# A change to a kernel

A Trainium2 kernel in raw Bass. Each change is traced through the code before it is run; then its result is given, and at the end why.

## The inputs

The reference program's inputs, by name, type and shape:

~~~text
x: float32 [3125, 256]
src: int32 [50000]
dst: int32 [50000]
edge_attr_2: float32 [50000, 2]
L0_gnn_W_forward: float32 [64, 256]
L0_gnn_W_reverse: float32 [64, 256]
L0_gnn_attn_forward: float32 [1, 4, 64]
L0_mix_Wq: float32 [4, 256, 256]
L0_mix_Wk: float32 [4, 256, 256]
L0_mix_Wv: float32 [4, 256, 256]
L0_mix_Wo: float32 [4, 256, 256]
L0_mix_bo: float32 [4, 256]
L0_mix_ln1_g: float32 [4, 256]
L0_mix_ln1_b: float32 [4, 256]
L0_mix_W1: float32 [4, 256, 1024]
L0_mix_b1: float32 [4, 1024]
L0_mix_W2: float32 [4, 1024, 256]
L0_mix_b2: float32 [4, 256]
L0_mix_ln2_g: float32 [4, 256]
L0_mix_ln2_b: float32 [4, 256]
L0_ffn_gate_w: float32 [256, 8]
L0_ffn_gate_b: float32 [8]
L0_ffn_W1: float32 [8, 256, 512]
L0_ffn_b1: float32 [8, 512]
L0_ffn_W2: float32 [8, 512, 256]
L0_ffn_b2: float32 [8, 256]
L1_gnn_weight: float32 [512, 256]
L1_gnn_bias: float32 [256]
L1_mix_w_qkv: float32 [256, 768]
L1_mix_b_qkv: float32 [768]
L1_mix_kln_g: float32 [32]
L1_mix_kln_b: float32 [32]
L1_mix_vln_g: float32 [32]
L1_mix_vln_b: float32 [32]
L1_mix_w1: float32 [256, 256]
L1_mix_b1: float32 [256]
L1_mix_w2: float32 [256, 256]
L1_mix_b2: float32 [256]
L1_ffn_Wr: float32 [256, 8]
L1_ffn_br: float32 [8]
L1_ffn_W1: float32 [8, 256, 256]
L1_ffn_b1: float32 [8, 256]
L1_ffn_g1: float32 [8, 256]
L1_ffn_be1: float32 [8, 256]
L1_ffn_m1: float32 [8, 256]
L1_ffn_v1: float32 [8, 256]
L1_ffn_W2: float32 [8, 256, 256]
L1_ffn_b2: float32 [8, 256]
L1_ffn_g2: float32 [8, 256]
L1_ffn_be2: float32 [8, 256]
L1_ffn_m2: float32 [8, 256]
L1_ffn_v2: float32 [8, 256]
L1_ffn_Wo: float32 [8, 256, 256]
L1_ffn_bo: float32 [8, 256]
~~~

## The kernel

This version passes the check below. Parts that the changes do not touch are left out, as marked.

~~~python
from contextlib import ExitStack, contextmanager
import concourse.bass as bass
from concourse import mybir
F32 = mybir.dt.float32
R32 = mybir.dt.float32r
I32 = mybir.dt.int32
ALU = mybir.AluOpType
ACT = mybir.ActivationFunctionType
AX = mybir.AxisListType
P = 128
D = 256
H = D // P
N = 3125
TP = 125
NT = N // TP
GT = 5
NG = NT // GT
# ... lines 18 to 20 left out
NCH = 400
RW = 100
RR = NCH // RW
CG = 10
NCG = NCH // CG
GC = CG // 2
PR = CG // 2
NPR = NCH // 2
W = 48
WS = 128
# ... lines 31 to 66 left out
FT = FF // P
NE = 8
MT = 4
# ... lines 70 to 76 stand in the diff
T_MOE = T_MIX + NL * T_LAYER
T_L1 = T_MOE + NT
T_FFN1 = T_L1 + NT
# ... lines 80 to 89 left out
Q_ROWS = Q_MOE + NG
Q_L1 = Q_ROWS + NG
Q_FFN1 = Q_L1 + NG
# ... lines 93 to 98 left out
def gps_kernel(nc, a, out, stop=99, dbg=None):
    with ExitStack() as ctx:
        build(nc, ctx, a, out, stop, dbg)
def build(nc, ctx, a, out, stop, dbg):
    def sem(name):
        return ctx.enter_context(nc.semaphore(name))
    def sb(name, shape, dt=F32, scope=ctx):
        return scope.enter_context(nc.sbuf_tensor(name, shape, dt))
    def dram(name, shape, dt=F32):
        return nc.dram_tensor(name, shape, dt).ap()
    table0 = dram("table0", (N, TW))
    table1 = dram("table1", (N, D))
# ... lines 111 to 114 left out
    iota_i = sb("iota_i", [P, WS], I32)
    iota = sb("iota", [P, WS])
    z = sb("z", [TP, NT, D])
    srcT = sb("srcT", [P, NCH + 2 * CG], I32)
    relT = sb("relT", [P, NCH + UC])
    restT = sb("restT", [P, NCH])
    base_i = sb("base_i", [1, NPR], I32)
    rest_i = sb("rest_i", [1, 1], I32)
# ... lines 123 to 128 left out
    hn = sb("hn", [TP, GT, D])
# ... lines 130 to 132 left out
    pa = ctx.enter_context(nc.psum_tensor("pa", [P, 3, 512], F32))
    pb = ctx.enter_context(nc.psum_tensor("pb", [P, 2, 512], F32))
    pt = ctx.enter_context(nc.psum_tensor("pt", [P, 2, 512], F32))
    pg = ctx.enter_context(nc.psum_tensor("pg", [P, 1, 512], F32))
    sg = ExitStack()
# ... lines 138 to 143 left out
    idx = sb("idx", [P, 2, GC], I32, sg)
# ... lines 145 to 167 left out
    s1.close()
    s3 = ExitStack()
# ... lines 170 to 174 left out
    oh = sb("oh", [P, 2, CG, W], F32, s3)
# ... lines 176 to 180 left out
    s3.close()
    s5 = ExitStack()
    qv = sb("qv", [TP, NT, QW], F32, s5)
    s5k = ExitStack()
    kk = sb("kk", [TP, NT, D], F32, s5k)
    s5k.close()
# ... lines 187 to 189 left out
    s5w = ExitStack()
    wqkv = [sb(f"wqkv{k}", [P, H, 3 * D], R32, s5w) for k in range(2)]
    s5w.close()
# ... lines 193 to 205 left out
    s5b = ExitStack()
    bqkv = sb("bqkv", [TP, 3 * D], F32, s5b)
    s5b.close()
# ... lines 209 to 214 left out
    s5.close()
    sg.close()
    s6 = ExitStack()
    xT = [sb(f"xT{k}", [P, NG, H, GT * TS], R32, s6) for k in range(2)]
    lg = sb("lg", [TP, NT, NE], F32, s6)
    lgm = sb("lgm", [TP, NT], F32, s6)
    lgb = sb("lgb", [TP, NE], F32, s6)
    gwf = sb("gwf", [P, H, NE], F32, s6)
# ... lines 223 to 229 stand in the diff
    cmp = sb("cmp", [TP, 2, NT, NE, NE], F32, s6a)
    rank = sb("rank", [TP, NT, NE], F32, s6a)
    eraw = sb("eraw", [P, 2, 2, 4 * D], F32, s6a)
    ew = [sb(f"ew{k}", [P, 2, 2, 4 * D], R32, s6a) for k in range(2)]
# ... lines 234 to 246 stand in the diff
    kvw = [sb(f"kvw{k}", [P, H, 2, D], R32, s7k) for k in range(2)]
    s7k.close()
    rw = [sb(f"rw{k}", [P, H, D], R32, s7) for k in range(2)]
# ... lines 250 to 253 left out
    lnkv = sb("lnkv", [TP, 2, 2, AD], F32, s7)
    kv = sb("kv", [TP, GT, 2, D], F32, s7)
# ... lines 256 to 261 stand in the diff
    kva = sb("kva", [P, H, P], F32, s7)
    rwf = sb("rwf", [P, H, D], F32, s7)
# ... lines 264 to 266 left out
    s7.close()
    s8 = ExitStack()
# ... lines 269 to 272 left out
    s8.close()
    s78.close()
    s9 = ExitStack()
# ... lines 276 to 281 left out
    s9.close()
    s6.close()
    wbank = [pa[:, 0], pa[:, 1], pa[:, 2], pb[:, 0], pb[:, 1]]
    kv_banks = [pg[:, 0], pb[:, 1]]
    ret_banks = [pg[:, 0], pt[:, 0]]
    s = {}
    for n in ("stage x_ld edge_ld w_ld const pool_w act_w dve_w dve_go act_go pe_go "
              "mvr sdr hn_ready t_ps t_hi t_lo y_ps y_used row_st "
              "idx_ready settle_DVE settle_PE settle_Pool settle_SP settle_Activation idx_used gat0 gat1 gat_used msg_ready msg_st0 msg_st1 "
              "msg_ld0 msg_ld1 msg_used wm_ready win_ps win_used "
              "acc_cp g_ps g_used out_st "
              "up_ps gf_done f_hi f_lo act_used raw_ld0 raw_ld1 raw_used par_ld par_used act5 pe5 dve5 ks_ready ks_used q_ready q_exp "
# ... lines 294 to 300 stand in the diff
    xg = a["x"].rearrange("(g t p) d -> g p t d", g=NG, p=TP)
    og = out.rearrange("(g t p) d -> g p t d", g=NG, p=TP)
# ... lines 303 to 305 left out
    def settle(eng):
        eng.sem_inc(s["settle_" + eng.engine.name], 1)
# ... lines 308 to 313 left out
    def rest_flag(eng):
        return eng.value_load(rest_i[0:1, 0:1], min_val=0, max_val=1)
    @block.sync
    def _(sp):
# ... lines 318 to 337 left out
        with sp.Fori(0, NG) as g:
            sp.wait_ge(s["y_used"], g * GT + GT + 3)
            sp.dma_start(t0[bass.ds(g, 1)].rearrange("o p t c -> p (o t) c"), trow[:, :, :]).then_inc(s["row_st"], 16)
# ... lines 341 to 344 left out
        def store_messages(first):
            with sp.Fori(0, NG) as i:
                for b in range(2):
                    sp.wait_ge(s["msg_ready"], (first + i) * 2 + (b + 2))
                    sp.dma_start(spill[bass.ds(first + i, 1)].rearrange("o p c -> p (o c)")[:, b * GC * MF:(b + 1) * GC * MF],
                                 m2[:, b].rearrange("p c f -> p (c f)")).then_inc(s[f"msg_st{b}"], 16)
        with sp.Fori(0, NL) as l:
            def of(name):
                return a["L0_mix_" + name][bass.ds(l, 1)]
# ... lines 354 to 385 left out
        with sp.Fori(0, NCG // 2) as i:
            for b in range(2):
                sp.wait_ge(s["msg_used"], i * 2 + b + 1)
                sp.dma_start(msg[:, b].rearrange("p c f -> p (c f)"),
                             spill[bass.ds(i * 2 + b, 1)].rearrange("o p c -> p (o c)")).then_inc(s[f"msg_ld{b}"], 16)
        with sp.If(rest_flag(sp) == 1):
            sp.wait_ge(s["msg_used"], NCG + 2)
            with sp.Fori(0, NCG) as n:
                sp.wait_ge(s["ra_used"], n + 1)
                sp.dma_start(msg[:, 0].rearrange("p c f -> p (c f)"),
                             spill[bass.ds(n, 1)].rearrange("o p c -> p (o c)")).then_inc(s["ra_ld"], 16)
# ... lines 397 to 404 left out
        sp.dma_start(be_[:, :], a["L0_ffn_b2"]).then_inc(s["p6_ld"], 16)
        with sp.Fori(0, NE // 2) as ep:
            for b in range(2):
# ... lines 408 to 410 left out
                sp.dma_start(eraw[:, b, 0, :].rearrange("p (h n) -> p h n", h=H),
                             a["L0_ffn_W1"][bass.ds(e, 1)].rearrange("o (h p) n -> p (o h) n", p=P)).then_inc(s[f"e_ld{b}"], 16)
                sp.dma_start(eraw[:, b, 1, :].rearrange("p (c n) -> p c n", n=D),
                             a["L0_ffn_W2"][bass.ds(e, 1)].rearrange("o (c p) n -> p (o c) n", p=P)).then_inc(s[f"e_ld{b}"], 16)
                sp.dma_start(eb1[:, b, :], a["L0_ffn_b1"][bass.ds(e, 1)].rearrange("o (c p) -> p (o c)", p=P),
# ... lines 416 to 422 left out
        with sp.Fori(0, NG) as g:
            sp.wait_ge(s["rows_ready"], g + 1)
            sp.dma_start(t1[bass.ds(g, 1)].rearrange("o p t c -> p (o t) c"), kv[:, :, 0, :]).then_inc(s["t1_st"], 16)
        def p7(out_, in_, slow=False):
            sp.dma_start(out_, in_, allow_slow_non_contiguous=slow).then_inc(s["p7_ld"], 16)
        p7(qw[:, :, :], a["L1_mix_w_qkv"].rearrange("(h p) n -> p h n", p=P))
        p7(bkv[:, :], a["L1_mix_b_qkv"].rearrange("(o n) -> o n", o=1).to_broadcast([TP, 3 * D]))
        for h in range(AH):
            p7(bq[h % 4 * AD:h % 4 * AD + AD, h // 4:h // 4 + 1],
               a["L1_mix_b_qkv"][h * 3 * AD:h * 3 * AD + AD].rearrange("(p o) -> p o", o=1), True)
# ... lines 433 to 439 stand in the diff
        p7(bsum[:, 0, :], a["L1_mix_b2"].rearrange("(o n) -> o n", o=1).to_broadcast([TP, D]))
        p7(bsum[:, 1, :], a["L1_gnn_bias"].rearrange("(o n) -> o n", o=1).to_broadcast([TP, D]))
# ... lines 442 to 451 left out
        p9(be_[:, :], a["L1_ffn_bo"])
# ... lines 453 to 455 left out
        with sp.Fori(0, NE // 2) as ep:
            for b in range(2):
                e = ep * 2 + b
                sp.wait_ge(s["f_split"], e + 1)
                for k, name in enumerate(("W1", "W2", "Wo")):
                    sp.dma_start(fraw[:, b, k * H:(k + 1) * H, :],
                                 a["L1_ffn_" + name][bass.ds(e, 1)].rearrange("o (h p) n -> p (o h) n", p=P)).then_inc(s[f"f_ld{b}"], 16)
# ... lines 463 to 468 left out
    def _(pool):
# ... lines 470 to 492 left out
        def fetch(slot, b):
            pool.wait_ge(s["idx_ready"], slot * 2 + (b + 1))
            settle(pool)
# ... lines 496 to 501 left out
        with pool.Fori(1, NCG) as slot:
            for b in range(2):
                fetch(slot, b)
# ... lines 505 to 511 left out
        def keep_tiles(t0, g):
            pool.wait_ge(s["t_lo"], t0 + (GT + 2))
            for k in range(2):
                nc.gpsimd.tensor_copy(xT[k][:, bass.ds(g, 1)].rearrange("p o h c -> p (o h) c"),
                                      hT[k][:, :, :, :].rearrange("p h t c -> p h (t c)")).then_inc(s["xT_ready"], 1)
        def split_expert(raw_, halves, loaded, value, used, used_value, raw_used, ready):
            pool.wait_ge(loaded, value)
            pool.wait_ge(used, used_value)
            settle(pool)
# ... lines 521 to 542 left out
            return
        me(nc.gpsimd.memset(acc1[:, :, :], 0.0))
        me.join(pool)
# ... lines 546 to 552 stand in the diff
                for c in range(UC):
                    pool.indirect_dma_start(out=x_rows[:, b, c, :], out_offset=None, in_=table1,
# ... lines 555 to 565 stand in the diff
                pool.wait_ge(s["rb_in"], n + 1)
                settle(pool)
                for c in range(UC):
                    pool.indirect_dma_start(out=x_rows[:, 0, c, :], out_offset=None, in_=table1,
                                            in_offset=bass.IndirectOffsetOnAxis(ap=idx1[:, 0, c:c + 1], axis=0)
# ... lines 571 to 584 left out
    def _(pe):
# ... lines 586 to 595 left out
        def y_product(y, k, j, rhs, cols=D, free=1):
            pe.wait_ge(s["y_used"], y + free)
            for h in range(H):
                last = hi_lo_products(pa[0:TP, k, 0:cols], lambda l: hT[l][:, h, j, 0:TP],
                                      lambda r: rhs(r, h), h == 0, h == H - 1)
            last.then_inc(s["y_ps"], 1)
# ... lines 602 to 626 left out
        with pe.Fori(0, NG) as g:
            for j in range(GT):
                transposes(g * GT + j, j, hn[:, j])
# ... lines 630 to 638 left out
        def down(F, f, tiles, rhs, first, last):
            pe.wait_ge(s["f_lo"], F + 3)
            for i in range(tiles):
                mm = hi_lo_products(pa[0:TP, i, 0:D], lambda l: act_[l][:, f % 4, i * TS:i * TS + TP], rhs, first, last)
                if last and i < tiles - 1:
                    mm.then_inc(s["y_ps"], 1)
# ... lines 645 to 649 left out
        with pe.Fori(0, NL) as l:
# ... lines 651 to 684 left out
            with pe.Fori(0, NG) as g:
# ... lines 686 to 694 left out
                pe.nop().then_inc(s["y_ps"], 2)
# ... lines 696 to 705 left out
            with pe.Fori(0, NG) as g:
                Tq, Yq, Fg = T + NT + g * (2 * GT), Y + (3 * NT + 2 * NG) + g * (2 * GT), F + g * (2 * FT)
                for j in range(GT):
                    transposes(Tq + j, j, hn[:, j])
# ... lines 710 to 712 left out
                for j in range(GT):
                    transposes(Tq + GT + j, j, hn[:, j])
                wait_tile(Tq + 2 * GT - 1)
                units = [(u, f) for u in range(2) for f in range(FT)]
                for n, (u, f) in enumerate(units):
                    if n == 0:
                        up(Fg, 0, SUB[0][1] * TS, lambda l_, k: w1[l_][:, k, 0:P], lambda r, k: tiles_of(0, k, r))
                    if n + 1 < len(units):
                        u1, f1 = units[n + 1]
# ... lines 722 to 732 left out
        with pe.Fori(0, NCG // 2) as i:
            for b in range(2):
                pe.wait_ge(s["wm_ready"], i * 2 + b + 1)
                for q in range(PR):
                    pe.wait_ge(s["win_used"], (i * 2 + b) * PR + (q + 1))
                    o = wbank[q][:, 0:3 * W].rearrange("p (k n) -> p k n", k=3)
# ... lines 739 to 742 left out
                    last.then_inc(s["win_ps"], 1)
        with pe.If(rest_flag(pe) == 1):
            pe.wait_ge(s["win_used"], NPR + PR)
# ... lines 746 to 754 left out
        for t in range(NT):
            if t >= 2:
                pe.wait_ge(s["g_used"], t - 1)
            for k in range(2):
                nc.tensor.transpose(pa[0:TP, t % 2, k * P:(k + 1) * P], acc[:, k, t * TP:(t + 1) * TP], ident[:, :])
            nc.tensor.transpose(pa[0:TP, t % 2, 2 * P:2 * P + MH + 1], acc[0:MH + 1, 2, t * TP:(t + 1) * TP],
# ... lines 761 to 764 left out
        def gates(t0, y0):
            with pe.Fori(0, NG) as g:
                for j in range(GT):
                    transposes(g * GT + (t0 + j), j, hn[:, j])
# ... lines 769 to 771 left out
        def bias_terms(y0, n0):
            with pe.Fori(0, NG) as g:
                pe.wait_ge(s["cw_go"], g * 2 + (n0 + 1))
                for j in range(GT):
                    last = nc.tensor.transpose(pb[0:NE, j // 4, j % 4 * P:j % 4 * P + TP], cws[:, j, :], ident[0:TP, 0:TP])
                last.then_inc(s["lg_go"], 1)
# ... lines 778 to 784 stand in the diff
                         first * TS:(first + n) * TS].rearrange("p o c -> p (o c)")
        pe.wait_ge(s["const"], 5)
# ... lines 787 to 795 left out
        def expert_group(e, b, g, nxt):
            units = [(u, f) for u in range(2) for f in range(MT)]
            for n, (u, f) in enumerate(units):
                if n + 1 < len(units):
                    expert_up(e, b, g, *units[n + 1])
# ... lines 801 to 814 left out
            expert_pair(ep, False)
        expert_pair(NE // 2 - 1, True)
# ... lines 817 to 845 stand in the diff
                    last = nc.tensor.matmul(pb[:, 0, h * P:(h + 1) * P], kv[:, j, 0, h * P:(h + 1) * P], kv[:, j, 1, h * P:(h + 1) * P],
                                            start=j == 0, stop=j == GT - 1)
# ... lines 848 to 853 left out
        for h in range(H):
            for k in range(H):
                nc.tensor.matmul(pa[:, k, h * P:(h + 1) * P], qT[:, h, k * P:(k + 1) * P], kva[:, h, :], start=True, stop=True)
        for h in range(H):
            last = nc.tensor.matmul(pa[:, 2, h:h + 1], kva[:, h, :], bq[:, h:h + 1], start=True, stop=True)
# ... lines 859 to 861 left out
        with pe.Fori(0, NG) as g:
            for u in range(2):
                F = (g * 2 + u) * 4 + F_RET
# ... lines 865 to 883 stand in the diff
                for c in range(UC):
                    pe.wait_ge(s["rb_oh"], w * UC + (c + 1))
                    for h in range(H):
                        last = nc.tensor.matmul(pb[:, h, 0:WS], x_rows[:, 0, c, h * P:(h + 1) * P], ohs1[:, :],
                                                start=c == 0, stop=c == UC - 1)
                    last.then_inc(s["rb_mm"], 1)
            pe.wait_ge(s["rb_sum"], 1)
        for t in range(NT):
            pe.wait_ge(s["y_used"], Y_AGG + t + 2)
            for h in range(H):
# ... lines 894 to 900 stand in the diff
        if stop < 9:
            return
# ... lines 903 to 918 left out
        def unit_d(b, u, Fb, y):
# ... lines 920 to 922 left out
            for i in range(tiles):
                for k in range(H):
                    mm = hi_lo_products(pa[0:TP, i, 0:D], lambda l: act9[l][:, 4 + k, i * TS:i * TS + TP],
                                        lambda r: fw[r][:, b, 2 * H + k, :], k == 0, k == H - 1)
                if i < tiles - 1:
                    mm.then_inc(s["y_ps"], 1)
# ... lines 929 to 957 left out
    def _(act):
# ... lines 959 to 961 left out
        def upper(t, j, y, F=None, kept=None):
            act.wait_ge(s["t_ps"], t + 1 + GT)
            if y is not None:
                act.wait_ge(s["y_ps"], y)
# ... lines 966 to 989 left out
        with act.Fori(0, NL) as l:
# ... lines 991 to 1002 left out
            def q_exp(g):
                act.wait_ge(s["q_ready"], l * NG + g + 1)
                nc.scalar.activation(hn[:, :, :], hn[:, :, :], ACT.Exp, scale=A_SCALE).then_inc(s["q_exp"], 1)
# ... lines 1006 to 1067 left out
        for t in range(NT):
# ... lines 1069 to 1071 left out
            nc.scalar.activation(hn[:, 0, :], g1[:, t, :], ACT.Square, accum_out=ss[:, t:t + 1]).then_inc(s["act9"], 1)
# ... lines 1073 to 1083 left out
        def hidden9(F, f, slot, n, bias, scale, free):
# ... lines 1085 to 1090 left out
            nc.scalar.activation(act9[0][:, slot, 0:n], gf[:, f % 2, 0:n], ACT.Copy).then_inc(s["f_hi"], 1)
# ... lines 1092 to 1128 left out
    def _(dve):
        me = Tally(s["dve_w"])
        def norm_stats(t0, src):
            dve.wait_ge(s["hn_ready"], t0 + 1)
            settle(dve)
            for j in range(GT):
                me(nc.vector.bn_stats(st6[:, j, :], src(j)))
            me.join(dve)
            settle(dve)
            for j in range(GT):
                me(nc.vector.bn_aggr(mv[:, j, :], st6[:, j, :]))
            me.join(dve)
            nc.vector.tensor_scalar(ve[:, :], mv[:, :, 1], EPS, None, ALU.add).then_inc(s["mvr"], 1)
        def norm_apply(q, t0, src):
            dve.wait_ge(s["sdr"], q + 1)
            me.link(dve, nc.vector.reciprocal(rstd[:, :], sd[:, :]))
            for j in range(GT):
                dve.wait_ge(s["t_ps"], t0 + j + 1)
                nc.vector.tensor_scalar(hn[:, j, :], src(j), mv[:, j, 0:1], rstd[:, j:j + 1],
                                        ALU.subtract, ALU.mult).then_inc(s["hn_ready"], 1)
        def norm(q, t0, src):
            norm_stats(t0, src)
            norm_apply(q, t0, src)
# ... lines 1152 to 1199 left out
        for r in range(RR):
# ... lines 1201 to 1207 left out
            nc.vector.tensor_copy(base_i[:, r // 2:NPR:RR // 2], pb[0:1, 1, P:P + RW]).then_inc(s["dve_go"], 1)
# ... lines 1209 to 1212 left out
        with loop(dve, NG, (me, 3 * GT + 1)) as g:
# ... lines 1214 to 1220 left out
            for j in range(GT):
                dve.wait_ge(s["y_ps"], g * GT + j + 1)
                nc.vector.tensor_copy(trow[:, j, :], pa[0:TP, j % 3, 0:TW]).then_inc(s["y_used"], 1)
        stage_end(dve, 1)
        def zt(t, n=1):
            part = z[:, t:t + n, :] if isinstance(t, int) else z[:, bass.ds(t, n), :]
            return part.rearrange("p o d -> p (o d)") if n == 1 else part
# ... lines 1228 to 1234 left out
        def add_y(y, k, out_ap, in_ap, F=None):
            if F is None:
                dve.wait_ge(s["y_ps"], y + 1)
            else:
                dve.wait_ge(s["act_used"], F + 5)
                dve.nop().then_inc(s["y_ps"], 1)
            nc.vector.tensor_tensor(out_ap, pa[0:TP, k, 0:D], in_ap, ALU.add).then_inc(s["y_used"], 1)
        def split(out_, in_, scale=None):
            if scale is None:
                me.link(dve, nc.vector.tensor_copy(out_[0], in_))
                me(nc.vector.tensor_tensor(out_[1], in_, out_[0], ALU.subtract))
            else:
                me.link(dve, nc.vector.tensor_scalar(out_[0], in_, scale, None, ALU.mult))
                me(nc.vector.scalar_tensor_tensor(out_[1], in_, scale, out_[0], ALU.mult, ALU.subtract))
        def messages(slot, parts=(0, 1)):
            for b in parts:
                n = slot * 2 + b
                dve.wait_ge(s[f"gat{b}"], slot * (16 * GC) + 16 * GC)
                dve.wait_ge(s[f"msg_st{b}"], slot * 16 + 16)
# ... lines 1254 to 1261 left out
                nc.vector.tensor_copy(idx[:, b, :], srcT[:, bass.ds((n + 2) * GC, GC)]).then_inc(s["idx_ready"], 1)
# ... lines 1263 to 1268 left out
        for b in range(2):
            nc.vector.tensor_copy(idx[:, b, :], srcT[:, b * GC:(b + 1) * GC]).then_inc(s["idx_ready"], 1)
# ... lines 1271 to 1276 left out
        with loop(dve, NL, (me, 33 + NG * (PER_G1 + PER_G3))) as l:
# ... lines 1278 to 1293 left out
            def qkv_group(g, ahead):
                for j in range(GT):
                    lower(T + g * GT + j, j)
                for j in range(GT):
                    for k in range(3):
# ... lines 1299 to 1306 left out
                        dve.wait_ge(s["y_ps"], Y + (g * GT + j) * 3 + k + 1)
# ... lines 1308 to 1340 left out
            with loop(dve, NG, (me, 1)) as g:
# ... lines 1342 to 1345 left out
                dve.wait_ge(s["y_ps"], Y + 3 * NT + g * 2 + 2)
# ... lines 1347 to 1443 left out
        dve.nop().then_inc(s["win_used"], PR)
# ... lines 1445 to 1450 left out
        def add_windows(n):
            starts = [dve.value_load(base_i[0:1, bass.ds(n * PR + q, 1)], min_val=0, max_val=N - 1) for q in range(PR)]
            for q, at in enumerate(starts):
                dve.wait_ge(s["win_ps"], n * PR + (q + 1))
                dve.wait_ge(s["win_used"], n * PR + (q + PR))
                nc.vector.tensor_tensor(acc[:, :, bass.ds(at, W)], acc[:, :, bass.ds(at, W)],
                                        wbank[q][:, 0:3 * W].rearrange("p (k n) -> p k n", k=3), ALU.add).then_inc(s["win_used"], 1)
# ... lines 1458 to 1470 left out
        def rest_one_hots(k, column, nodes, one_hot, free, ready):
            dve.wait_ge(free, k + 1)
            settle(dve)
            nc.vector.tensor_tensor(one_hot[:, :], nodes[:, :], restT[:, bass.ds(column, 1)].to_broadcast([P, WS]),
                                    ALU.is_equal).then_inc(ready, 1)
        with dve.If(rest_flag(dve) == 1):
# ... lines 1477 to 1479 left out
            with loop(dve, NCG, (mr, 3 + 4 * NW)) as n:
                dve.wait_ge(s["ra_ld"], n * 16 + 16)
                dve.wait_ge(s["ra_mm"], n * (NW * CG) + 1)
                settle(dve)
                mr(nc.vector.tensor_copy(iow[:, :], iota[:, :]))
                mr(nc.vector.tensor_tensor(wm[:, 0], msg[:, 0].unsqueeze(2).to_broadcast([P, CG, MH, MF]),
                                           ex[:, bass.ds(n * CG, CG), 0:MH].unsqueeze(3).to_broadcast([P, CG, MH, MF]), ALU.mult))
                mr(nc.vector.tensor_copy(ex_s[:, 0], ex[:, bass.ds(n * CG, CG), :]))
                mr.join(dve)
                dve.nop().then_inc(s["ra_used"], 1)
                with loop(dve, NW, (mr, 4)) as w:
# ... lines 1491 to 1493 left out
                    settle(dve)
                    for k, ps in enumerate((pb[:, 0, 0:WS], pb[:, 1, 0:WS], pg[:, 0, 0:WS])):
                        rows_ = MH + 1 if k == 2 else P
                        at = acc[0:rows_, k, bass.ds(w * WS, WS)]
                        mr(nc.vector.tensor_tensor(at, at, ps[0:rows_], ALU.add))
# ... lines 1499 to 1503 left out
        for t in range(NT):
            dve.wait_ge(s["g_ps"], t + 1)
            ps = pa[0:TP, t % 2]
# ... lines 1507 to 1518 left out
        def gate_logits(q0, t0, y0):
            with loop(dve, NG, (me, 2 * GT + 1)) as g:
                norm(g + q0, g * GT + t0, lambda j: zt(g * GT + j))
                for j in range(GT):
                    lower(g * GT + (t0 + j), j)
                for j in range(GT):
                    dve.wait_ge(s["y_ps"], g * GT + (y0 + j + 1))
                    nc.vector.tensor_tensor(lg[:, bass.ds(g * GT + j, 1), :].rearrange("p o e -> p (o e)"),
                                            pa[0:TP, j % 3, 0:NE], lgb[:, :], ALU.add).then_inc(s["y_used"], 1)
# ... lines 1528 to 1536 left out
        def bias_sums(y0, cw0, lg0):
            with dve.Fori(0, NG) as g:
                nc.vector.tensor_copy(cws[:, :, :], lg[:, bass.ds(g * GT, GT), :]).then_inc(s["cw_go"], 1)
# ... lines 1540 to 1548 stand in the diff
                    add_y(g * GT + (y0 + j), j % 3, zt(g * GT + j), zt(g * GT + j))
        def weights_of(e, g, y):
            dve.wait_ge(s["y_used"], y + 3)
            settle(dve)
            nc.vector.tensor_copy(cwg[:, 0, :], lg[:, bass.ds(g * GT, GT), bass.ds(e, 1)].rearrange("p t o -> p (t o)")).then_inc(s["cwg_in"], 1)
        def add_weighted(y, k, j, t, done=None):
            if done is None:
                dve.wait_ge(s["y_ps"], y + 1)
            else:
                dve.wait_ge(s["act_used"], done)
                dve.nop().then_inc(s["y_ps"], 1)
            nc.vector.scalar_tensor_tensor(zt(t), pa[0:TP, k, 0:D], cwg[:, 0, j:j + 1], zt(t),
# ... lines 1561 to 1563 left out
        split([w[:, :, :] for w in gw], gwf[:, :, :])
# ... lines 1565 to 1579 left out
        with dve.Fori(0, NE // 2) as ep:
            for b in range(2):
                e = ep * 2 + b
                with dve.Fori(0, NG) as g:
                    Fg, y = (e * NG + g) * (2 * MT) + F_MOE, (e * NG + g) * GT + Y_EXP
                    weights_of(e, g, y)
                    dve.wait_ge(s["cwg_in"], e * NG + g + 1)
# ... lines 1587 to 1597 left out
        with loop(dve, NG, (me, 3 * GT + 1)) as g:
            norm_stats(T_L1, lambda j: zt(g * GT + j))
            dve.wait_ge(s["sdr"], g + (Q_ROWS + 1))
            me.link(dve, nc.vector.reciprocal(rstd[:, :], sd[:, :]))
            dve.wait_ge(s["t1_st"], g * 16 + 16)
            settle(dve)
            for j in range(GT):
# ... lines 1605 to 1638 stand in the diff
        me(nc.vector.memset(pb[:, 0, 0:D], 0.0))
        me.join(dve)
        dve.nop().then_inc(s["dve7"], 1)
        def add_kv(g):
            dve.wait_ge(s["g7"], g + 1)
            settle(dve)
            me.join(dve)
            me.link(dve, nc.vector.tensor_tensor(kva[:, :, :], kva[:, :, :], pb[:, 0, 0:D].rearrange("p (h c) -> p h c", h=H), ALU.add))
        kv_all = kv[:, :, :, :].rearrange("p t k (a c) -> p (t k a) c", c=AD)
        kvq_all = kvq[:, :, :, :].rearrange("p t k (a c) -> p (t k a) c", c=AD)
# ... lines 1649 to 1661 stand in the diff
                    dve.wait_ge(s["y_ps"], y + k + 1)
                    nc.vector.tensor_tensor(kv[:, j, k, :].rearrange("p (a c) -> p a c", c=AD),
# ... lines 1664 to 1687 stand in the diff
                me.join(dve)
        with loop(dve, NG, (me, 2 * GT + 1 + 2 + 2 + 1 + 2 + 4 + 1)) as g:
            kv_group(g)
            add_kv(g)
            dve.nop().then_inc(s["kv_ready"], 1)
# ... lines 1693 to 1699 stand in the diff
        dve.wait_ge(s["pe7"], 2)
        me(nc.vector.tensor_copy(rwf[:, :, :], pa[:, 0:H, 0:D]))
        me(nc.vector.tensor_copy(rb[:, :], pa[:, 2, 0:H]))
# ... lines 1703 to 1706 left out
        split([w[:, :, :] for w in rw], rwf[:, :, :])
        split([w[:, :, :] for w in mw], mraw[:, :, :])
        me.join(dve)
        dve.nop().then_inc(s["dve7"], 1)
        with dve.Fori(0, NG) as g:
            for u in range(2):
                F = (g * 2 + u) * 4 + F_RET
# ... lines 1714 to 1725 stand in the diff
            mr = Tally(s["rb_w"])
            dve.nop().then_inc(s["rb_mm"], 1)
            with loop(dve, NU, (mr, 1 + 3 * NW)) as n:
                dve.wait_ge(s["rb_mm"], n * (NW * UC) + 1)
                settle(dve)
                nc.vector.tensor_copy(idx1[:, 0, :], srcT[:, bass.ds(n * UC, UC)]).then_inc(s["rb_in"], 1)
                mr(nc.vector.tensor_copy(iow1[:, :], iota[:, :]))
                mr.join(dve)
                dve.wait_ge(s["rb_ld"], n * (16 * UC) + 16 * UC)
                settle(dve)
                with loop(dve, NW, (mr, 3)) as w:
                    for c in range(UC):
                        rest_one_hots((n * NW + w) * UC + c, n * UC + c, iow1, ohs1, s["rb_mm"], s["rb_oh"])
                    dve.wait_ge(s["rb_mm"], (n * NW + w) * UC + (UC + 1))
                    settle(dve)
                    for k in range(H):
                        at_ = acc1[:, k, bass.ds(w * WS, WS)]
# ... lines 1743 to 1746 left out
        for t in range(NT):
            dve.wait_ge(s["y_ps"], Y_AGG + t + 1)
            me.link(dve, nc.vector.tensor_copy(g1[:, t, :], pb[0:TP, t % 2, 0:D]))
            nc.vector.scalar_tensor_tensor(g1[:, t, :], pa[0:TP, t % 3, 0:D], dinv[:, t:t + 1], g1[:, t, :],
# ... lines 1751 to 1760 left out
        split([w[:, :, :] for w in gw], gwf[:, :, :])
# ... lines 1762 to 1778 left out
        def lower9(F, slot, u):
            n = SUB[u][1] * TS
            for f in range(2):
                dve.wait_ge(s["f_hi"], F + (3 + f))
                nc.vector.tensor_tensor(act9[1][:, slot + f, 0:n], gf[:, f, 0:n], act9[0][:, slot + f, 0:n],
# ... lines 1784 to 1788 left out
        def ffn_expert(e, first, last):
            def two(g, head, tail):
# ... lines 1791 to 1799 left out
                dve.wait_ge(s["cwg_in"], e * NG + g + (NE * NG + 1))
# ... lines 1801 to 1831 left out
~~~

## The check

Each version is built for the chip and then run in the instruction-level simulator with its race detector on. The run must end, and the outputs must be finite and agree with the reference within bounds. A version can fail by a data race, a semaphore race, a deadlock, NaN or inf, wrong values, a read of memory that it has not written, or a refusal by the build. The simulator fills memory that was never written with NaN and refuses most reads of bytes that still belong to an earlier tile.

## Change 1, to the kernel above

~~~diff
--- before.py
+++ after.py
@@ -70,7 +70,8 @@
 SUB = ((0, 3), (3, 2))
 A_SCALE = float(AD) ** -0.25
 QW = D + 2 * (P + 2)
-UC = 4
+UC = 2
+UB = 5
 NU = NCH // UC
 SU = NU // (2 * NG)
 T_MIX, T_LAYER = NT, 3 * NT
@@ -223,7 +224,6 @@
     gw = [sb(f"gw{k}", [P, H, NE], R32, s6) for k in range(2)]
     cwg = sb("cwg", [TP, 2, GT], F32, s6)
     cws = sb("cws", [TP, GT, NE], F32, s6)
-    cwT = sb("cwT", [NE, GT, P], F32, s6)
     be_ = sb("be_", [NE, D], F32, s6)
     s6a = ExitStack()
     tri = sb("tri", [TP, NE, NE], F32, s6a)
@@ -234,13 +234,13 @@
     eb1 = sb("eb1", [P, 2, MT], F32, s6a)
     s6a.close()
     s78 = ExitStack()
-    aw = sb("aw", [P, 2 * H, D], F32, s78)
+    aw = sb("aw", [P, H, D], F32, s78)
     awo = [sb(f"awo{k}", [P, H, D], R32, s78) for k in range(2)]
     bsum = sb("bsum", [TP, 3, D], F32, s78)
     acc1 = sb("acc1", [P, H, NP], F32, s78)
-    x_rows = sb("x_rows", [P, 2, UC, D], F32, s78)
-    idx1 = sb("idx1", [P, 2, UC], I32, s78)
-    oh1 = sb("oh1", [P, 2, UC, W], F32, s78)
+    x_rows = sb("x_rows", [P, UB, UC, D], F32, s78)
+    idx1 = sb("idx1", [P, UB, UC], I32, s78)
+    oh1 = sb("oh1", [P, UB, UC, W], F32, s78)
     s7 = ExitStack()
     qw = sb("qw", [P, H, 3 * D], F32, s7)
     s7k = ExitStack()
@@ -256,6 +256,9 @@
     kvm = sb("kvm", [TP, GT, 2 * AH], F32, s7)
     s7k = ExitStack()
     kvq = sb("kvq", [TP, GT, 2, D], F32, s7k)
+    s7k.close()
+    s7k = ExitStack()
+    awr = sb("awr", [P, H, D], F32, s7k)
     s7k.close()
     mw = [sb(f"mw{k}", [P, 2 * H, D], R32, s7) for k in range(2)]
     mw_end = sb("mw_end", [P, GT * 2 * D - 4 * H * D], F32, s7)
@@ -294,7 +297,7 @@
               "xin_ld xT_ready p6_ld lg_go ex_go cw_go e_ld0 e_ld1 e_split e_ready "
               "t1_st rows_ready p7_ld kv_go sq_go kv_ready pe7 dve7 g7 "
               "ra_ld ra_in ra_used ra_oh ra_mm ra_w rb_ld rb_in rb_used rb_oh rb_mm rb_w rb_sum "
-              "cwt cwg_in ix1 rw0 rw1 rw_used o1_ready p8 "
+              "cwt cwg_in ix1 rw0 rw1 rw2 rw3 rw4 rw_used o1_ready p8 "
               "p9_ld f_ld0 f_ld1 f_split bn_go act9").split():
         s[n] = sem(n)
     block = ctx.enter_context(nc.Block())
@@ -433,7 +436,8 @@
         for n, name in enumerate("kv"):
             p7(lnkv[:, n, 0, :], a[f"L1_mix_{name}ln_g"].rearrange("(o n) -> o n", o=1).to_broadcast([TP, AD]))
             p7(lnkv[:, n, 1, :], a[f"L1_mix_{name}ln_b"].rearrange("(o n) -> o n", o=1).to_broadcast([TP, AD]))
-        p7(aw[:, :, :], a["L1_gnn_weight"].rearrange("(h p) n -> p h n", p=P))
+        p7(awr[:, :, :], a["L1_gnn_weight"][0:D].rearrange("(h p) n -> p h n", p=P))
+        p7(aw[:, :, :], a["L1_gnn_weight"][D:2 * D].rearrange("(h p) n -> p h n", p=P))
         p7(mraw[:, 0:H, :], a["L1_mix_w1"].rearrange("(h p) n -> p h n", p=P))
         p7(mraw[:, H:2 * H, :], a["L1_mix_w2"].rearrange("(h p) n -> p h n", p=P))
         p7(mb1[:, :], a["L1_mix_b1"].rearrange("(h p) -> p h", p=P), True)
@@ -546,7 +550,7 @@
         pool.nop().then_inc(s["const"], 1)
         pool.wait_ge(s["t1_st"], 16 * NG + 16)
         def fetch_rows(first):
-            for b in range(2):
+            for b in range(UB):
                 pool.wait_ge(s["ix1"], first + (b + 1))
                 pool.wait_ge(s["rw_used"], first + (b + 1))
                 settle(pool)
@@ -555,11 +559,13 @@
                                             in_offset=bass.IndirectOffsetOnAxis(ap=idx1[:, b, c:c + 1], axis=0)
                                             ).then_inc(s[f"rw{b}"], 16)
         with pool.Fori(0, NG) as g:
+            fetch_rows(g * SU)
+            fetch_rows(g * SU + UB)
             keep_tiles(g * GT + T_L1, g)
-            with pool.Fori(0, SU // 2) as i:
-                fetch_rows(g * SU + i * 2)
-        with pool.Fori(NU // 4, NU // 2) as i:
-            fetch_rows(i * 2)
+            fetch_rows(g * SU + 2 * UB)
+            fetch_rows(g * SU + 3 * UB)
+        with pool.Fori(NU // (2 * UB), NU // UB) as i:
+            fetch_rows(i * UB)
         stage_end(pool, 7)
         with pool.If(rest_flag(pool) == 1):
             with pool.Fori(0, NU) as n:
@@ -778,7 +784,7 @@
                 pe.wait_ge(s["cw_go"], g * 2 + (n0 + 2))
                 for j in range(GT):
                     pe.wait_ge(s["y_used"], g * GT + (y0 + j) + (2, 2, 1, 1, 1)[j])
-                    nc.tensor.matmul(pa[0:TP, j % 3, 0:D], cwT[:, j, 0:TP], be_[:, :], start=True, stop=True).then_inc(s["y_ps"], 1)
+                    nc.tensor.matmul(pa[0:TP, j % 3, 0:D], hn[0:NE, j, 0:TP], be_[:, :], start=True, stop=True).then_inc(s["y_ps"], 1)
         def x_cols(g, u, k, r):
             first, n = SUB[u]
             return xT[r][:, bass.ds(g, 1) if not isinstance(g, int) else slice(g, g + 1), k,
@@ -817,29 +823,31 @@
         stage_end(pe, 6)
         if stop < 7:
             return
-        def unit_windows(slot, k, banks):
-            b = k % 2
-            pe.wait_ge(s[f"rw{b}"], slot * (SU // 2 * 16 * UC) + (k // 2 + 1) * (16 * UC))
-            pe.wait_ge(s["o1_ready"], slot * SU + (k + 1))
-            for q in range(2):
-                pe.wait_ge(s["win_used"], slot * (2 * SU) + (NPR + PR - 1 + 2 * k + q))
+        def unit_windows(slot, units, banks):
+            for k in units:
+                b = k % UB
+                pe.wait_ge(s[f"rw{b}"], slot * (SU // UB * 16 * UC) + (k // UB + 1) * (16 * UC))
+                pe.wait_ge(s["o1_ready"], slot * SU + (k + 1))
+                pe.wait_ge(s["win_used"], slot * SU + (NPR + PR - 1 + k))
                 for h in range(H):
-                    for c in (2 * q, 2 * q + 1):
-                        last = nc.tensor.matmul(banks[q][:, h * W:(h + 1) * W], x_rows[:, b, c, h * P:(h + 1) * P],
-                                                oh1[:, b, c, :], start=c == 2 * q, stop=c == 2 * q + 1)
+                    for c in range(UC):
+                        last = nc.tensor.matmul(banks[k % 2][:, h * W:(h + 1) * W], x_rows[:, b, c, h * P:(h + 1) * P],
+                                                oh1[:, b, c, :], start=c == 0, stop=c == UC - 1)
                 last.then_inc(s["win_ps"], 1)
         pe.wait_ge(s["dve7"], 1)
         with pe.Fori(0, NG) as g:
+            unit_windows(g, range(0, 4), kv_banks)
             for j in range(GT):
                 transposes(g * GT + (T_L1 + j), j, hn[:, j])
+            unit_windows(g, range(4, 6), kv_banks)
             for j in range(GT):
                 wait_tile(g * GT + (T_L1 + j))
                 for k in range(2):
                     n = 2 * j + k
                     y_product(g * (2 * GT) + (Y_L1 + n), n % 3, j, lambda r, h: kvw[r][:, h, k, :], free=3 if n == 0 else 1)
-                unit_windows(g, j, kv_banks)
-            for k in range(GT, SU):
-                unit_windows(g, k, kv_banks)
+                if j % 2:
+                    unit_windows(g, (6 + j // 2,), kv_banks)
+            unit_windows(g, range(8, SU), kv_banks)
             pe.wait_ge(s["kv_ready"], g + 1)
             for h in range(H):
                 for j in range(GT):
@@ -865,19 +873,17 @@
                 n = SUB[u][1] * TS
                 for f in range(2):
                     up(F + f, f, n, lambda l, k: rw[l][:, k, f * P:(f + 1) * P], lambda r, k: x_cols(g, u, k, r))
-                for k in range(2):
-                    unit_windows(g + NG, u * GT + k, ret_banks)
+                unit_windows(g + NG, range(u * 10, u * 10 + 4), ret_banks)
                 pe.wait_ge(s["f_lo"], F + 4)
                 for f in range(2):
                     up(F + 2 + f, f, n, lambda l, k: mw[l][:, k, f * P:(f + 1) * P], lambda r, k: act_[r][:, k, 0:n])
                 pe.wait_ge(s["up_ps"], F + 4)
                 pe.nop().then_inc(s["act_used"], 2)
                 pe.wait_ge(s["y_used"], g * GT + (Y_RET + SUB[u][0] + 3))
-                for k in range(2, 4):
-                    unit_windows(g + NG, u * GT + k, ret_banks)
+                unit_windows(g + NG, range(u * 10 + 4, u * 10 + 8), ret_banks)
                 for f in range(2):
                     down(F + 2 + f, 2 + f, SUB[u][1], lambda r: mw[r][:, H + f, :], f == 0, f == 1)
-                unit_windows(g + NG, u * GT + 4, ret_banks)
+                unit_windows(g + NG, range(u * 10 + 8, u * 10 + 10), ret_banks)
         stage_end(pe, 7)
         with pe.If(rest_flag(pe) == 1):
             with pe.Fori(0, NU * NW) as w:
@@ -894,7 +900,7 @@
                 hi_lo_products(pb[0:TP, t % 2, 0:D], lambda l: xT[l][:, t // GT, h, t % GT * TS:t % GT * TS + TP],
                                lambda r: awo[r][:, h, :], h == 0, h == H - 1)
             for h in range(H):
-                last = nc.tensor.matmul(pa[0:TP, t % 3, 0:D], acc1[:, h, t * TP:(t + 1) * TP], aw[:, H + h, :],
+                last = nc.tensor.matmul(pa[0:TP, t % 3, 0:D], acc1[:, h, t * TP:(t + 1) * TP], aw[:, h, :],
                                         start=h == 0, stop=h == H - 1)
             last.then_inc(s["y_ps"], 1)
         stage_end(pe, 8)
@@ -1540,9 +1546,9 @@
                 dve.wait_ge(s["lg_go"], g + (lg0 + 1))
                 dve.wait_ge(s["cw_go"], g * 2 + (cw0 + 1))
                 settle(dve)
-                nc.vector.tensor_copy(cwT[:, 0:4, 0:TP],
+                nc.vector.tensor_copy(hn[0:NE, 0:4, 0:TP],
                                       pb[0:NE, 0, :].rearrange("p (j c) -> p j c", j=4)[:, :, 0:TP]).then_inc(s["cwt"], 1)
-                nc.vector.tensor_copy(cwT[:, 4, 0:TP], pb[0:NE, 1, 0:TP]).then_inc(s["cwt"], 1)
+                nc.vector.tensor_copy(hn[0:NE, 4, 0:TP], pb[0:NE, 1, 0:TP]).then_inc(s["cwt"], 1)
                 dve.wait_ge(s["cwt"], g * 2 + (cw0 + 2))
                 dve.nop().then_inc(s["cw_go"], 1)
                 for j in range(GT):
@@ -1605,34 +1611,34 @@
                 me(nc.vector.tensor_scalar(kv[:, j, 0, :], zt(g * GT + j), mv[:, j, 0:1], rstd[:, j:j + 1], ALU.subtract, ALU.mult))
             me.join(dve)
             dve.nop().then_inc(s["rows_ready"], 1)
-        for b in range(2):
+        for b in range(UB):
             nc.vector.tensor_copy(idx1[:, b, :], srcT[:, b * UC:(b + 1) * UC]).then_inc(s["ix1"], 1)
-        dve.nop().then_inc(s["rw_used"], 2)
+        dve.nop().then_inc(s["rw_used"], UB)
         dve.wait_ge(s["const"], 6)
         def one_hots1(n, b):
             nc.vector.tensor_tensor(oh1[:, b], iota[:, 0:W].unsqueeze(1).to_broadcast([P, UC, W]),
                                     (relT[:, n * UC:(n + 1) * UC] if isinstance(n, int) else relT[:, bass.ds(n * UC, UC)]).unsqueeze(2).to_broadcast([P, UC, W]),
                                     ALU.is_equal).then_inc(s["o1_ready"], 1)
-        def add_unit_windows(slot, k, banks):
-            n, b = slot * SU + k, k % 2
-            one_hots1(n + 1, 1 - b)
-            for q in range(2):
-                at = dve.value_load(base_i[0:1, bass.ds(n * 2 + q, 1)], min_val=0, max_val=N - 1)
-                dve.wait_ge(s["win_ps"], slot * (2 * SU) + (NPR + 1 + 2 * k + q))
-                dve.wait_ge(s["win_used"], slot * (2 * SU) + (NPR + PR + 2 * k + q))
+        def add_unit_windows(slot, units, banks):
+            for k in units:
+                n, b = slot * SU + k, k % UB
+                one_hots1(n + 1, (k + 1) % UB)
+                at = dve.value_load(base_i[0:1, bass.ds(n, 1)], min_val=0, max_val=N - 1)
+                dve.wait_ge(s["win_ps"], slot * SU + (NPR + 1 + k))
+                dve.wait_ge(s["win_used"], slot * SU + (NPR + PR + k))
                 nc.vector.tensor_tensor(acc1[:, :, bass.ds(at, W)], acc1[:, :, bass.ds(at, W)],
-                                        banks[q][:, 0:H * W].rearrange("p (k n) -> p k n", k=H), ALU.add).then_inc(s["win_used"], 1)
-            dve.wait_ge(s[f"rw{b}"], slot * (SU // 2 * 16 * UC) + (k // 2 + 1) * (16 * UC))
-            settle(dve)
-            nc.vector.tensor_copy(idx1[:, b, :], srcT[:, bass.ds((n + 2) * UC, UC)]).then_inc(s["ix1"], 1)
-            dve.nop().then_inc(s["rw_used"], 1)
+                                        banks[k % 2][:, 0:H * W].rearrange("p (k n) -> p k n", k=H), ALU.add).then_inc(s["win_used"], 1)
+                dve.wait_ge(s[f"rw{b}"], slot * (SU // UB * 16 * UC) + (k // UB + 1) * (16 * UC))
+                settle(dve)
+                nc.vector.tensor_copy(idx1[:, b, :], srcT[:, bass.ds((n + UB) * UC, UC)]).then_inc(s["ix1"], 1)
+                dve.nop().then_inc(s["rw_used"], 1)
         one_hots1(0, 0)
-        dve.wait_ge(s["p7_ld"], 320)
+        dve.wait_ge(s["p7_ld"], 336)
         for h in range(H):
             w3 = qw[:, h, :].rearrange("p (a x) -> p a x", x=3 * AD)
             for k in range(2):
                 split([w[:, h, k, :].rearrange("p (a c) -> p a c", c=AD) for w in kvw], w3[:, :, (k + 1) * AD:(k + 2) * AD])
-            split([w[:, h, :] for w in awo], aw[:, h, :])
+            split([w[:, h, :] for w in awo], awr[:, h, :])
             me(nc.vector.tensor_copy(rwf[:, h, :].rearrange("p (a c) -> p a c", c=AD), w3[:, :, 0:AD]))
         me(nc.vector.tensor_tensor(bsum[:, 2, :], bsum[:, 0, :], bsum[:, 1, :], ALU.add))
         me(nc.vector.memset(kva[:, :, :], 0.0))
@@ -1649,13 +1655,17 @@
         kvm_all = kvm[:, :, :].rearrange("p t a -> p (t a)")
         kvm_wide = kvm_all.unsqueeze(2).to_broadcast([TP, GT * 2 * AH, AD])
         def kv_group(g):
-            norm(g + Q_L1, g * GT + T_L1, lambda j: zt(g * GT + j))
+            add_unit_windows(g, range(0, 2), kv_banks)
+            norm_stats(g * GT + T_L1, lambda j: zt(g * GT + j))
+            add_unit_windows(g, range(2, 4), kv_banks)
+            norm_apply(g + Q_L1, g * GT + T_L1, lambda j: zt(g * GT + j))
             dve.wait_ge(s["hn_ready"], g * GT + (T_L1 + GT) + 1)
             settle(dve)
             me.link(dve, nc.vector.tensor_tensor(zt(g * GT, GT), zt(g * GT, GT), hn[:, :, :], ALU.add))
             me(nc.vector.tensor_tensor(zt(g * GT, GT), zt(g * GT, GT), bsum[:, 2, :].unsqueeze(1).to_broadcast([TP, GT, D]), ALU.add))
             for j in range(GT):
                 lower(g * GT + (T_L1 + j), j)
+            add_unit_windows(g, range(4, 6), kv_banks)
             for j in range(GT):
                 y = g * (2 * GT) + (2 * j + Y_L1)
                 for k in range(2):
@@ -1664,24 +1674,24 @@
                                             pa[0:TP, (2 * j + k) % 3, 0:D].rearrange("p (a c) -> p a c", c=AD),
                                             bkv[:, :].rearrange("p (a x) -> p a x", x=3 * AD)[:, :, (k + 1) * AD:(k + 2) * AD],
                                             ALU.add).then_inc(s["y_used"], 1)
-                add_unit_windows(g, j, kv_banks)
+                if j % 2:
+                    add_unit_windows(g, (6 + j // 2,), kv_banks)
             dve.wait_ge(s["y_used"], g * (2 * GT) + (Y_L1 + 2 * GT + 3))
             settle(dve)
             me.link(dve, nc.vector.tensor_reduce(kvm_all, kv_all, AX.X, ALU.add))
             me.link(dve, nc.vector.tensor_scalar(kvm_all, kvm_all, 1.0 / AD, None, ALU.mult))
             nc.vector.tensor_tensor(kv_all, kv_all, kvm_wide, ALU.subtract).then_inc(s["kv_go"], 1)
-            for k in (5, 6):
-                add_unit_windows(g, k, kv_banks)
+            add_unit_windows(g, range(8, 11), kv_banks)
             dve.wait_ge(s["sq_go"], g * 2 + 1)
             settle(dve)
             me.link(dve, nc.vector.tensor_reduce(kvm_all, kvq_all, AX.X, ALU.add))
             nc.vector.tensor_scalar(kvm_all, kvm_all, 1.0 / AD, EPS, ALU.mult, ALU.add).then_inc(s["kv_go"], 1)
-            for k in (7, 8, 9):
-                add_unit_windows(g, k, kv_banks)
+            add_unit_windows(g, range(11, 14), kv_banks)
             dve.wait_ge(s["sq_go"], g * 2 + 2)
             me.link(dve, nc.vector.reciprocal(kvm_all, kvm_all))
             me.link(dve, nc.vector.tensor_tensor(kv_all, kv_all, kvm_wide, ALU.mult))
             for n, op in enumerate((ALU.mult, ALU.add)):
+                add_unit_windows(g, range(14 + 3 * n, 17 + 3 * n), kv_banks)
                 for k in range(2):
                     part = kv[:, :, k, :].rearrange("p t (a c) -> p t a c", c=AD)
                     me(nc.vector.tensor_tensor(part, part, lnkv[:, k, n, :].unsqueeze(1).unsqueeze(1).to_broadcast([TP, GT, AH, AD]), op))
@@ -1693,7 +1703,7 @@
         add_kv(NG)
         for h in range(H):
             me.link(dve, nc.vector.scalar_tensor_tensor(kva[:, h, :], kva[:, h, :], 1.0 / N, blocks[:, :], ALU.mult, ALU.mult))
-        dve.wait_ge(s["win_used"], NG * 2 * SU + NPR + PR)
+        dve.wait_ge(s["win_used"], NG * SU + NPR + PR)
         dve.wait_ge(s["pe7"], 1)
         nc.vector.tensor_copy(qT[:, :, :], pt[:, :, 0:D]).then_inc(s["dve7"], 1)
         dve.nop().then_inc(s["dve7"], 1)
@@ -1714,12 +1724,11 @@
                 for f in range(4):
                     lower_f(F + f, f, SUB[u][1] * TS)
                     if f % 2:
-                        for k in (f - 1, f):
-                            add_unit_windows(g + NG, u * GT + k, ret_banks)
+                        add_unit_windows(g + NG, range(u * 10 + 2 * (f - 1), u * 10 + 2 * (f + 1)), ret_banks)
                 for i in range(SUB[u][1]):
                     t = SUB[u][0] + i
                     add_y(g * GT + (Y_RET + t), i, zt(g * GT + t), zt(g * GT + t), F + 3 if i == SUB[u][1] - 1 else None)
-                add_unit_windows(g + NG, u * GT + 4, ret_banks)
+                add_unit_windows(g + NG, range(u * 10 + 8, u * 10 + 10), ret_banks)
         dve.wait_ge(s["y_used"], Y_AGG + 3)
         stage_end(dve, 7)
         with dve.If(rest_flag(dve) == 1):
~~~

### Trace

1. Hunks in order.
 - `UC` 4→2 and new `UB = 5`, so NU = 200 and SU = 200 // 10 = 20.
 - `cwT` removed. `aw` is halved. `x_rows`, `idx1` and `oh1` get UB slots.
 - `awr` is placed in its own s7k scope, on the base of `kvq`, where `mw[0]` also starts.
 - Semaphores rw2, rw3 and rw4 are added. The gnn weight load is split in two.
 - Pool `fetch_rows` takes UB units, and `keep_tiles` sits between the second and third fetch.
 - PE bias matmul reads `hn[0:NE, j, 0:TP]`. `unit_windows` takes a range, with one window per unit, in kv_banks or ret_banks.
 - PE aggregation reads `aw[:, h, :]`.
 - DVE writes the bias transposes into `hn`. `add_unit_windows`, the `p7_ld` wait of 336, `awr` in the split, the kv_group order, the final `win_used` wait and the ret loop change.

2. Space per partition. x_rows 8192→10240, oh1 1536→1920, idx1 32→40, aw 4096→2048, cwT −2560, awr inside kvq's 10240 bytes. s78 grows by about 400 and s6 shrinks by 2560, so stages 7 and 8 net about −2150. No phase grows. The printed semaphore names number a little over a hundred, and three more still fit in the 256 on the core, of which some are reserved.

3. Coverage of units. Pool in group g fetches g·20+0..4, +5..9, then +10..14 and +15..19; g=4 ends at 99. Then `pool.Fori(NU // (2 * UB), NU // UB)` is 20..39, giving first = 100..195 and ending at unit 199. DVE in kv_group does 0-1, 2-3, 4-5, 6 (j=1), 7 (j=3), 8-10, 11-13, 14-16, 17-19: twenty units. PE does 0-3, 4-5, 6, 7, 8-19, the same order. In the ret loop DVE at f=1 gives range(0,4), at f=3 range(4,8), then 8-9, plus 10 for u=1; PE has the same ranges. SU is divisible by 5 and by 2, so `k % UB` and the bank parity carry over between slots.

4. Do row counts agree? Each unit issues UC=2 DMAs of 16, so 32 on rw{b}. A slot holds 4 units per b, 128 = `SU // UB * 16 * UC`. Slot 0, k=7: b=2, wait 64. Slot 5, k=0: 5·128+32 = 672, and rw0 has had 20 earlier units (640) plus this one. Slot 9, k=19: 9·128+128 = 1280 = 40 units·32. Only the full sum meets each wait. The next DMA pair on rw{b} needs rw_used, which DVE raises after its own wait on rw{b}, so two units never share the count in flight.

5. Window counts. Entering, win_ps is 200 and win_used 205. Unit 0: PE waits 204, DVE waits win_ps 201 and win_used 205, then makes 206. Unit 2 (same bank) waits PE at 206, so unit 0 is drained. Slot 4, k=19: DVE waits win_ps 80+201+19 = 300 and leaves win_used 305; the check before reading `pt` is 5·20+205 = 305. Slot 9, k=19 reads `base_i` at 199 of 200. One window covers two chunks, matching NPR = NCH // 2.

6. Slot reuse. `one_hots1(n + 1, (k + 1) % UB)` overwrites the slot of unit k−4, whose matmuls ended before DVE passed win_ps for it. `x_rows[:, b]` is refetched after rw_used, raised after win_ps of unit k. `idx1[:, b]` is rewritten after both DMAs reading it landed. For unit n, Pool waits ix1 and rw_used ≥ n+1; both start at 5 and gain one per unit.

7. Bounds. one_hots1 at n+1=200 reads relT 400..401 of 402. The idx copy at n=199 reads srcT 408..409 of 420; `messages` already reads (79+2)·5+4 = 409. The code filling relT's tail is left out.

8. Can `keep_tiles` behind ten fetches close a cycle? Unit 9 needs rw_used 10, meaning unit 4 used. DVE reaches unit 4 after the five `lower` calls, which need the transposes. PE issues the transposes after units 0-3, and unit 3 needs unit 1 used; DVE does 0-1 ahead of norm_stats and 2-3 ahead of norm_apply. PE's units 4-5 follow the transposes, needing units 2 and 3 used. So unit 4 is used without keep_tiles(g), Pool then passes its t_lo wait, and units from 10 follow. Group g+1's hT reuse needs xT_ready of g, issued ahead of unit g·20+10. No cycle. The part of `upper` that handles `kept` is left out.

9. Rest of the kv group. PE units 8-19 drain against DVE 8-19, while ACT's sq_go needs only kv_go. kv_ready comes after unit 19 and then `add_kv(g)`, whose g7 wait is on an earlier PE product. In the ret loop, f_lo F+4 is made before DVE's first four units, and PE's units 4-7 precede its downs while DVE's precede add_y. Both sides match.

10. PSUM. kv_banks are pg 0 and pb 1; the kv product and `add_kv` use pb 0, transposes pt, y_products pa. Moving units 0-3 to the group head meets none of these. At g=0, PE waits dve7 ≥ 1, after the memset. Within one bank the h=0 pair finishes before h=1's start clears the bits; the Trainium skill's PSUM page says clearing touches bits and not data, so h=0's sums survive. Bank 1 changes from pb to pt after win_used 305 and the dve7 steps.

11. `hn` in place of `cwT`. Written by `tensor_copy(hn[0:NE, 0:4, 0:TP], ...)` and the j=4 copy, with cwt, then cw_go, then the PE read at partitions 0-7 against `be_` at 0-7; K=8, M=125, F32, legal. Is an older hn reader open? Gate transposes of hn precede the gate y_ps, which DVE waits on in gate_logits. Is a rewrite early? Every add_y waits for its y_ps before the next g, so all five reads are over. Later norms write whole `hn[:, j, :]` before transposing. ACT's Square into `hn[:, 0, :]` stands before the stage 9 gates; calls in the left-out lines cannot be traced.

12. `awr`. Loaded by p7 from rows 0..255 after the rows_ready loop, when DVE has accumulated every expert product; read by split, joined before dve7. The aliasing `kvq` is written by ACT after kv_go, later on DVE, and `mw[0]` later still. `aw` now holds rows 256..511, so PE's `aw[:, h, :]` is the old `aw[:, H + h, :]`. p7 calls: 1+1+8+4+1+2+1+2 = 20, 320; one more makes 336. A left-out wait at 320 on another engine would become loose; none is printed.

13. DVE order and tallies. Unit code calls no `me`, so 2·GT+1+2+2+1+2+4+1 holds. Between n=0 and n=1 of the layer-norm affine stands `me.join(dve)`, and units only sit beside it. `mv` and `rstd` are not touched by units 2-3. register loads stay at 20 windows per group.

14. acc1 moves 2048 bytes down, to offset 9216 in the region s6a used, over more of `cmp`, which DVE's ranking reads well ahead of the experts. Pool's guard before the memset is left out.

15. Weighing. Counts, slots, banks and aliases all close. The riskiest new access is the bias transposes in `hn`, closed by the y_ps waits in gate_logits and add_y; next is `awr` under `kvq`, closed by the join before dve7. What remains open includes a hidden p7_ld wait or a hidden user of hn. The forecast is a pass.

Verdict before the run: it passes the check (chance of passing: 82 in 100).

### Result

The version passed the check.

## Why change 1 passed

A near version deadlocked:

~~~text
DeadlockException: Deadlock detected!
simulate(): machine quiescent with 6 timeline(s) still parked — deadlock:
  Core 0: DVE waits for PE, PE waits for PL, PL waits for DVE.
  The program has branches, so an instruction said to be still to come may never run.
  Core 0: DVE is stuck at I-12469 (RegisterAlu, just before kernel.py:1627): win_ps (Sem137) is 200 and must be >= 201. PE I-3965 (Matmult, kernel.py:832) would add 1, but comes 5 instructions after I-15985, where PE is stuck; 39 more instructions would add to it.
[cut]
~~~

From that version to this one:

~~~diff
--- before.py
+++ after.py
@@ -560,7 +560,9 @@
                                             ).then_inc(s[f"rw{b}"], 16)
         with pool.Fori(0, NG) as g:
+            fetch_rows(g * SU)
+            fetch_rows(g * SU + UB)
             keep_tiles(g * GT + T_L1, g)
-            with pool.Fori(0, SU // UB) as i:
-                fetch_rows(g * SU + i * UB)
+            fetch_rows(g * SU + 2 * UB)
+            fetch_rows(g * SU + 3 * UB)
         with pool.Fori(NU // (2 * UB), NU // UB) as i:
             fetch_rows(i * UB)
~~~

The riskiest place is Pool's `keep_tiles(g * GT + T_L1, g)`. It waits for `t_lo`, which the DVE's `lower` calls feed. `kv_group` now runs `add_unit_windows` for units 0-1 and 2-3 before those calls, and PE runs `unit_windows(g, range(0, 4), kv_banks)` before the group's transposes. So rows for units 0-3 must be fetched before Pool waits for `t_lo`. `fetch_rows(g * SU)` ahead of `keep_tiles` ensures it.

The second call, `fetch_rows(g * SU + UB)`, also ends safely ahead of `keep_tiles`. Unit 9 needs `rw_used` 10, which is unit 4 used. Unit 4 follows the `lower` calls but needs only the first fetch.

The near version put `keep_tiles` ahead of every fetch. Its message has DVE short of `win_ps` 201 with the value at 200, which is unit 0 of group 0. PE waits for Pool, likely on `rw0`, in front of I-3965, the matmul that would add one. Pool waits for DVE, likely in `keep_tiles` on `t_lo`. The lines that differ are just this order.

The deciding rule comes from the code: each engine passes its waits in program order, so a producer may not sit behind a wait that its consumer feeds only after using what that producer makes. The message confirms the cycle. The remaining counts close in the printed code, and the simulator pass agrees.

The trace in hindsight. The forecast was right. Step 8 decided it: it followed Pool's ten fetches ahead of `keep_tiles` against the order of DVE and PE, and found that unit 9 needs only unit 4 used, a unit that depends only on the first fetch. It did not state the reverse, that units 0-3 must be fetched before `keep_tiles`, which the near run shows. Steps 7, 8, 11, 12 and 14 left points to unprinted lines: the tail of `relT`, `upper` with `kept`, other users of `hn`, another `p7_ld` wait and Pool's guard before the `acc1` memset. The pass shows that none of these fails in the simulator; it settles nothing about the chip, which was not run.

To carry over. When consumer work moves ahead of a stage on two engines, check on the third engine that its producer instructions stand ahead of any wait fed by that stage, and that prefetches placed there need only units that can finish before it.
